# A change to a kernel

A Trainium2 kernel in raw Bass. Each change is traced through the code before it is run; then its result is given, and at the end why.

## The inputs

The reference program's inputs, by name, type and shape:

~~~text
L0_attn_x: float32 [8, 1024, 128]
L0_attn_Qw: float32 [128, 128]
L0_attn_Kw: float32 [128, 128]
L0_attn_Vw: float32 [128, 128]
L0_ffn_Wg: float32 [16, 128]
L0_ffn_bias_corr: float32 [16]
L0_ffn_W1: float32 [16, 64, 128]
L0_ffn_W2: float32 [16, 128, 64]
L0_ffn_Ws1: float32 [128, 128]
L0_ffn_Ws2: float32 [128, 128]
~~~

## The kernel

This version passes the check below. Parts that the changes do not touch are left out, as marked.

~~~python
import itertools
from contextlib import ExitStack
import concourse.bass as bass
from concourse import mybir
F32 = mybir.dt.float32
F32R = mybir.dt.float32r
BF16 = mybir.dt.bfloat16
I32 = mybir.dt.int32
ALU = mybir.AluOpType
ACT = mybir.ActivationFunctionType
AX = mybir.AxisListType
P = 128
# ... lines 13 to 22 left out
class FfnSems:
    def __init__(self, sem, tag):
        self.stat = sem(tag + "stat")
        self.var_done = sem(tag + "var_done")
        self.rstd_done = sem(tag + "rstd_done")
        self.shift_done = sem(tag + "shift_done")
# ... lines 29 to 35 left out
        self.sig_done = sem(tag + "sig_done")
# ... lines 37 to 44 left out
        self.wT_done = sem(tag + "wT_done")
# ... lines 46 to 54 left out
        self.res_done = sem(tag + "res_done")
class AttentionSems:
    def __init__(self, sem):
# ... lines 58 to 63 stand in the diff
        self.zlo_done = sem("a_zlo_done")
        self.q_done = sem("a_q_done")
        self.qhi_done = sem("a_qhi_done")
        self.qlo_done = sem("a_qlo_done")
# ... lines 68 to 79 stand in the diff
    E, I, _ = W1.shape
    NT = B * S // P
    TG = 4
    GT = TG * P
    NG = NT // TG
    F = E * I + Ws1.shape[0]
    NCH = F // P
    NC = E * I // P
    QT = S // P
    EG = E // N_GRP
    UN = 2
    AHEAD = 4
    HB = 3
    RING = 6
# ... lines 94 to 99 stand in the diff
    out_v = out.rearrange("b (t p) d -> p (b t) d", p=P)
    scratch = nc.dram_tensor("scratch", [2, NG, E, GT], F32, kind="Internal").ap()
    with ExitStack() as ctx:
        def sb(name, shape, dt=F32):
            return ctx.enter_context(nc.sbuf_tensor(name, shape, dt))
        def sem(name):
            return ctx.enter_context(nc.semaphore(name))
        x_sb = sb("x_sb", [P, NT + PADT, D])
        w_raw = sb("w_raw", [P, 2 * NCH * P])
# ... lines 109 to 122 left out
        vw = sb("vw", [P, D])
        bias_bc = sb("bias_bc", [P, E])
        ident = sb("ident", [P, P])
# ... lines 126 to 134 left out
        rstd, wroot = roots[:, 0:TG], roots[:, TG:2 * TG]
# ... lines 136 to 141 stand in the diff
        x_hi = sb("x_hi", [P, UN, GT], F32R)
        x_lo = sb("x_lo", [P, UN, GT], F32R)
# ... lines 144 to 159 left out
        wb = sb("wb", [P, UN, NC, GT])
        s_sb = sb("s_sb", [P, RING, GT])
        shared = sb("shared", [P, PR * S])
        shared_r = sb("shared_r", [P, 2 * RING * GT], F32R)
# ... lines 164 to 166 left out
        oT = sb("oT", [P, GT])
        zn = sb("zn", [P, UN, QT, D])
# ... lines 169 to 171 left out
        q_lo = [x_lo[:].rearrange("p u n -> p (u n)"), shared_r[:, S:2 * S]]
        nmax = sb("nmax", [P, UN, QT])
        rsum = sb("rsum", [P, UN, QT])
# ... lines 175 to 183 stand in the diff
        tr_ps = psum[:, 5, :]
        lg_ps = psum[:, 6, 0:P]
# ... lines 186 to 192 stand in the diff
                ends = itertools.accumulate((TG * E,) * 5 + (TG * N_GRP,) * 2 + (E, 2 * TG, TG))
                cut = [home[:, a:b] for a, b in itertools.pairwise((0, *ends))]
# ... lines 195 to 199 left out
                self.bias = cut[7]
# ... lines 201 to 207 stand in the diff
        x_in = [sem(f"x_in{g}") for g in range(4)]
# ... lines 209 to 215 left out
        FF = [FfnSems(sem, "f0_"), FfnSems(sem, "f1_")]
        AT = AttentionSems(sem)
        def wait(eng, s, value):
            if not (isinstance(value, int) and value <= 0):
                eng.wait_ge(s, value)
        def nothing(step):
# ... lines 222 to 224 left out
        def _(sp):
# ... lines 226 to 232 left out
            for g in range(2, 4):
                sp.dma_start(x_sb[:, TG * g:TG * (g + 1), :], x_v[:, TG * g:TG * (g + 1), :]).then_inc(x_in[g], 16)
            sp.dma_start(x_sb[:, 4 * TG:NT, :], x_v[:, 4 * TG:NT, :]).then_inc(x_rest, 16)
            sp.dma_start(qk_raw[:, 0, :], Qw).then_inc(small_in, 16)
            sp.dma_start(qk_raw[:, 1, :], Kw).then_inc(small_in, 16)
# ... lines 238 to 253 stand in the diff
                        cs = slice(half * NC // 2, (half + 1) * NC // 2)
                        for e in range(P // I):
                            src = scratch[phase, bass.ds(n, 1)].rearrange("n (c e) t -> (n e) c t", e=P // I)[e:e + 1, cs, :]
                            sp.dma_start(wb[e * I:(e + 1) * I, u, cs], src.broadcast_to([I, NC // 2, GT])).then_inc(F.w_loaded[u][half], 16)
# ... lines 258 to 276 stand in the diff
        def _(pool):
            nc.gpsimd.memset(ident[:], 0.0).then_inc(self_done, 1)
# ... lines 279 to 285 left out
            nc.gpsimd.memset(x_sb[:, NT:NT + PADT, :], 0.0).then_inc(const_done, 1)
            def inv_std(S_, n, var, out_, readers):
                pool.wait_ge(S_.var_done, n + 1)
                for r, count in readers:
                    wait(pool, r, count)
# ... lines 291 to 296 stand in the diff
                    wait(pool, F.scw_done, g)
                    nc.gpsimd.tensor_tensor(wroot, wsum, neg_half[:, 0:TG], ALU.pow).then_inc(F.norm_done, 1)
# ... lines 299 to 304 left out
                def x_lo_part(g, u):
                    pool.wait_ge(F.xhi_done, g + 1)
                    nc.gpsimd.tensor_tensor(x_lo[:, u, :], x_f[:, u, :], x_hi[:, u, :].bitcast(F32),
                                            ALU.subtract).then_inc(F.xlo_done, 1)
                def inv(n):
                    inv_std(F, n, var, rstd, [(F.xn_done, n), (F.xn2_done, n)])
                def inv_and_norm_root(g):
# ... lines 312 to 316 left out
                    nc.gpsimd.tensor_tensor(roots[:], powers[:], neg_half[:, 0:2 * TG], ALU.pow).then_inc(F.rstd_done, 1)
                def start():
                    inv(0)
                    inv(1)
                    if F is FF[0]:
# ... lines 322 to 338 stand in the diff
                            j = u * NCH + c
                            if c == 1 and not last:
                                inv_and_norm_root(g)
                            if c == 6 and not last:
# ... lines 343 to 358 stand in the diff
            copy = lambda o, i, scale=1.0: nc.scalar.activation(o, i, ACT.Copy, scale=scale)
            sc.dma_start(w2_raw[:, 0:NC, :].rearrange("h c (j i) -> h (c j) i", i=I),
                         W2.rearrange("e h i -> h e i")).then_inc(w2_in, 16)
            sc.dma_start(w2_raw[:, NC, :], Ws2).then_inc(w2_in, 16)
            sc.wait_ge(const_done, 1)
            nc.scalar.activation(warm[:], neg_half[:], ACT.Sigmoid)
            def normalise(F, g, t):
                if t == 0:
                    sc.wait_ge(F.shift_done, g + 1)
                    wait(sc, F.xnT_done, g)
                ins = nc.scalar.activation(xn[:, t, :], x_sb[:, bass.ds(g * TG + t, 1), :].rearrange("p t d -> p (t d)"),
                                           ACT.Identity, bias=shift[:, t:t + 1], scale=rstd[:, t:t + 1])
                if t == TG // 2 - 1:
                    ins.then_inc(F.xn_done, 1)
                if t == TG - 1:
                    ins.then_inc(F.xn2_done, 1)
            def ffn(F, phase):
# ... lines 376 to 391 left out
                def wT_copy(g, src):
                    sc.wait_ge(F.scwT_done, g + 1)
                    wait(sc, F.w_stored, 16 * g)
                    copy(wT[:], src[0:E * TG, 0:P]).then_inc(F.wT_done, 1)
# ... lines 396 to 435 left out
                def start(k):
                    for n in range(PREP):
                        if k == (1, 3, 9, 16)[n]:
                            first_half(n)
                        if k == (2, 4, 10, 17)[n]:
                            x_copy(n, n % UN, tr_ps)
                        if n < 3 and k == (3, 5, 11)[n]:
                            sigmoid(n, n % UN, tr_ps, by_exp=True)
# ... lines 444 to 450 stand in the diff
                    for u in range(UN):
# ... lines 452 to 470 left out
                def run(first_extra, last_extra):
# ... lines 472 to 478 left out
            def attention(close_ffn, start_ffn, lead_ffn):
                A = AT
                def z_hi_copy(b, u, half, src):
                    sc.wait_ge(A.t_done, 2 * b + half + 1)
                    copy(z_hi[:, u, half * 512:half * 512 + 512], src).then_inc(A.zhi_done, 1)
                def q_hi_copy(b, u, half, src):
# ... lines 485 to 557 stand in the diff
                flat = lambda a, k: a[:, 4 * k:4 * k + 4, :].rearrange("p c n -> p (c n)")
                if w < 2:
                    copy(flat(w1_hi, w), src).then_inc(wt_hi, 1)
# ... lines 561 to 569 left out
            def attention_matrix():
                copy(identb[:], ident[:]).then_inc(m_copied, 1)
                sc.wait_ge(m_done, 1)
                copy(m_f[:], o_ps[1][:, 0:P], scale=float(D) ** -0.5).then_inc(m_copied, 1)
                sc.wait_ge(m_copied, 2)
                copy(m_hi[:], m_f[:]).then_inc(m_hi_done, 1)
            sc.wait_ge(const_done, 4)
# ... lines 577 to 586 stand in the diff
            tt = nc.vector.tensor_tensor
            f32 = lambda ap: ap.bitcast(F32)
            v.wait_ge(const_done, 4)
            nc.vector.memset(cand[:, :, E:E + 4], ABSENT).then_inc(FF[0].stat, 1)
            nc.vector.memset(scw[:, E:, :], 0.0).then_inc(FF[0].stat, 1)
            n_const = 2
            v.wait_ge(FF[0].stat, n_const)
            def weights_lo(w):
                v.wait_ge(wt_hi, w + 1)
                src = wt_ps[w]
# ... lines 597 to 609 left out
            def norm_mean(S_, n, bn_, mv_, tiles, base):
                v.wait_ge(S_.stat, base + n * (2 * tiles) + tiles)
                carry(0)
                for t in range(tiles):
                    nc.vector.bn_aggr(mv_[:, t, :], bn_[:, t, :]).then_inc(S_.stat, 1)
            def norm_eps(S_, n, mv_, tiles, base, out_):
                v.wait_ge(S_.stat, base + (n + 1) * (2 * tiles))
                nc.vector.tensor_scalar(out_, mv_[:, 0:tiles, 1], LN_EPS, None, ALU.add).then_inc(S_.var_done, 1)
            def ffn(F, phase):
# ... lines 619 to 621 left out
                def home(g, beyond):
                    return on_sb if phase == 1 and isinstance(g, int) and g <= beyond else on_ps
# ... lines 624 to 631 left out
                def stats(g, tiles):
                    norm_stats(F, bn, g * TG, tiles)
                def mean(g):
                    wait(v, F.shift_done, g)
                    norm_mean(F, g, bn, home(g, PREP).mv, TG, base)
                    norm_eps(F, g, home(g, PREP).mv, TG, base, var)
                def normalise(g, t):
                    v.wait_ge(F.shift_done, g + 1)
                    wait(v, F.xnT_done, g)
                    ins = nc.vector.tensor_scalar(xn[:, t, :], x_sb[:, bass.ds(g * TG + t, 1), :].rearrange("p t d -> p (t d)"),
                                                  rstd[:, t:t + 1], shift[:, t:t + 1], ALU.mult, ALU.add)
                    if t == TG - 1:
                        ins.then_inc(F.xn2_done, 1)
# ... lines 645 to 652 stand in the diff
                    def after(k):
# ... lines 654 to 869 left out
            def attention(close_ffn, start_ffn, lead_ffn):
                A = AT
                def z_lo_part(b, u, half, src):
                    v.wait_ge(A.zhi_done, 2 * b + half + 1)
                    cs = slice(half * 512, half * 512 + 512)
                    tt(z_lo[:, u, cs], src, f32(z_hi[:, u, cs]), ALU.subtract).then_inc(A.zlo_done, 1)
                def q_lo_part(b, u, half, src):
                    v.wait_ge(A.qhi_done, 2 * b + half + 1)
                    cs = slice(half * 512, half * 512 + 512)
                    tt(q_lo[u][:, cs], src, f32(q_hi[u][:, cs]), ALU.subtract).then_inc(A.qlo_done, 1)
                def row_max(b, t, u):
# ... lines 881 to 908 stand in the diff
                        stats(0, 0)
                    if k == 1:
                        stats(0, 1)
# ... lines 912 to 973 stand in the diff
            opening0()
            begin_attention, run_attention, end_attention = attention(close0, start1, lead1)
            run0(nothing, begin_attention)
# ... lines 977 to 980 left out
        def _(pe):
            mm = nc.tensor.matmul
# ... lines 983 to 986 left out
            def weights_transpose(w):
                dst = wt_ps[w]
# ... lines 989 to 1004 left out
            def ffn(F, phase):
# ... lines 1006 to 1018 left out
                def w_transpose(g, dst, sigmoids=0):
                    pe.wait_ge(F.scw_done, g + 1)
                    wait(pe, F.sig_done, sigmoids)
                    wait(pe, F.wT_done, g)
                    nc.tensor.transpose(dst[:, 0:P], scw[:].rearrange("p e t -> p (e t)"), ident[:]).then_inc(F.scwT_done, 1)
# ... lines 1024 to 1046 left out
                def opening():
# ... lines 1048 to 1072 left out
                    w_transpose(1, wT_ps, sigmoids=3)
                    pe.wait_ge(m_copied, 2)
                    lead(AHEAD - 1)
# ... lines 1076 to 1082 stand in the diff
                    if k == 12:
# ... lines 1084 to 1090 stand in the diff
                    for u in range(UN):
                        g = i * UN + u
                        for c in range(NCH):
# ... lines 1094 to 1105 left out
                            if c == 7 and not last:
                                wait(pe, F.xf_done, g + PREP)
                                wait(pe, F.res_done, g)
                                xn_transpose(g + PREP, tr_ps)
# ... lines 1110 to 1117 stand in the diff
                    body(NG // UN - 1, False, True, last_extra)
                def close():
                    o_transpose(NG - 1, NG + 2)
                return opening, start, lead, run, close
# ... lines 1122 to 1131 stand in the diff
                    cs = slice(half * 512, half * 512 + 512)
                    split3(dst, m_hi[:], m_lo[:], z_hi[:, u, cs], z_lo[:, u, cs]).then_inc(A.q_done, 1)
                def score(b, t, u):
                    if t % HQ == 0:
                        pe.wait_ge(A.qlo_done, 2 * b + t // HQ + 1)
                    wait(pe, A.exp_done, QT * b + t - 1)
                    dst = sc_ps[t % 2]
                    w = (t + 1) * P
                    qs = slice(t * P, (t + 1) * P)
                    for c0 in range(0, w, 512):
                        c1 = min(c0 + 512, w)
# ... lines 1143 to 1246 stand in the diff
            opening0()
            begin_attention, run_attention, end_attention = attention(close0, start1, lead1)
            run0(nothing, begin_attention)
# ... lines 1250 to 1270 left out
~~~

## The check

Each version is built for the chip and then run in the instruction-level simulator with its race detector on. The run must end, and the outputs must be finite and agree with the reference within bounds. A version can fail by a data race, a semaphore race, a deadlock, NaN or inf, wrong values, a read of memory that it has not written, or a refusal by the build. The simulator fills memory that was never written with NaN and refuses most reads of bytes that still belong to an earlier tile.

## Change 1, to the kernel above

~~~diff
--- before.py
+++ after.py
@@ -58,6 +58,7 @@
         self.stat = sem("a_stat")
         self.var_done = sem("a_var_done")
         self.rstd_done = sem("a_rstd_done")
+        self.shift_done = sem("a_shift_done")
         self.zn_done = sem("a_zn_done")
         self.t_done = sem("a_t_done")
         self.zhi_done = sem("a_zhi_done")
@@ -68,12 +69,13 @@
         self.sc_done = sem("a_sc_done")
         self.max_done = sem("a_max_done")
         self.exp_done = sem("a_exp_done")
-        self.tp_done = sem("a_tp_done")
-        self.pT_done = sem("a_pT_done")
-        self.u_done = sem("a_u_done")
+        self.blocks_done = sem("a_blocks_done")
+        self.moved = [sem(f"a_moved{r}") for r in range(4)]
+        self.mixed = sem("a_mixed")
         self.uT_done = sem("a_uT_done")
         self.out_done = sem("a_out_done")
         self.rinv_done = sem("a_rinv_done")
+        self.scaled = sem("a_scaled")
         self.fin_done = sem("a_fin_done")
 def macaron_kernel(nc, x, Qw, Kw, Vw, Wg, bias_corr, W1, W2, Ws1, Ws2, out):
     B, S, D = x.shape
@@ -94,6 +96,10 @@
     WHOLE = (5,)
     PREP = 4
     PR = 4
+    ZHOME = (0, 2, 1, 0, 2, 1, 0, 1)
+    Q = 32
+    NQ = P // Q
+    MOVES = NQ * NQ * 16
     PADT = 3 * TG
     assert D == P and Ws1.shape[0] == P and NCH * UN % RING == 0 and NCH * UN % HB == 0 and NG % UN == 0 and PADT >= QT >= 2 * TG
     x_v = x.rearrange("b (t p) d -> p (b t) d", p=P)
@@ -136,6 +142,7 @@
         a_bn = sb("a_bn", [P, QT, 6])
         a_mv = sb("a_mv", [P, QT, 2])
         a_rstd = sb("a_rstd", [P, QT])
+        a_shift = sb("a_shift", [P, QT])
         shift = sb("shift", [P, TG])
         xn = sb("xn", [P, TG, D])
         x_f = sb("x_f", [P, UN, GT])
@@ -175,9 +182,24 @@
         rinv = sb("rinv", [P, 2, QT // 2])
         prob = shared[:].rearrange("p (r n) -> p r n", r=PR)
         HQ = QT // 2
-        pT = [w_raw[:, 0:HQ * HQ * P].rearrange("p (k q) -> p k q", k=HQ),
-              wb[:, 1].rearrange("p c n -> p (c n)")[:, 0:QT * HQ * P].rearrange("p (k q) -> p k q", k=QT)]
-        uT = s_sb[:, AHEAD:AHEAD + 2, :]
+        HP = QT // 2
+        keys = [2 * r + 2 for r in range(HP)]
+        size = [NQ * n * 2 * Q for n in keys]
+        late = sb("late", [P, size[2]])
+        s_flat = s_sb[:].rearrange("p r n -> p (r n)")
+        wb_flat = wb[:, 1].rearrange("p c n -> p (c n)")
+        r_tail = shared_r[:, 2 * S:2 * S + size[0] + size[1]].bitcast(F32)
+        sent = [s_flat[:, 0:size[0]], s_flat[:, size[0]:size[0] + size[1]], late[:], wb_flat[:, 0:size[3]]]
+        got = [r_tail[:, 0:size[0]], r_tail[:, size[0]:], wb_flat[:, size[3]:size[3] + size[2]], w_raw[:, 0:size[3]]]
+        sent = [ap.rearrange("p (j x) -> p j x", j=NQ) for ap in sent]
+        got = [ap.rearrange("p (i x) -> p i x", i=NQ) for ap in got]
+        z_homes = [zn[:, 0], zn[:, 1], x_f[:].rearrange("p u (t d) -> p (u t) d", d=D)]
+        def z_home(b):
+            return z_homes[ZHOME[b]]
+        def uT(b, half):
+            if half == 0:
+                return wb_flat[:, size[3] + size[2]:size[3] + size[2] + GT]
+            return late[:, 0:GT] if b == B - 1 else s_sb[:, RING - 1, :]
         psum = ctx.enter_context(nc.psum_tensor("psum", [P, 8, 512], F32))
         up_ps = [psum[:, b, :] for b in range(HB)]
         o_ps = [psum[:, 3, :], psum[:, 4, :]]
@@ -186,7 +208,6 @@
         wT_ps = psum[:, 6, P:2 * P]
         v_ps = psum[:, 7, :]
         sc_ps = [psum[:, 0:2, :].rearrange("p a n -> p (a n)"), psum[:, 2:4, :].rearrange("p a n -> p (a n)")]
-        tp_ps = psum[:, 4:6, :].rearrange("p a n -> p (a n)")
         misc_ps = psum[:, 6, :]
         class RouteTiles:
             def __init__(self, home):
@@ -201,7 +222,7 @@
                 self.mv = per_tile(cut[8])
                 self.wsum = cut[9]
         on_sb, on_ps = RouteTiles(rt_sb[:]), RouteTiles(v_ps)
-        q_ps, z_ps = psum[:, 1, :], psum[:, 3, :]
+        half_ps = psum[:, 4, :]
         u_ps = psum[:, 7, :]
         wt_ps = [psum[:, b, :] for b in (0, 1, 3, 4, 2)]
         N_SETS = len(wt_ps)
@@ -238,16 +259,19 @@
             sp.dma_start(vw[:], Vw).then_inc(small_in, 16)
             def ffn(phase):
                 F = FF[phase]
-                def spread(n, u):
+                def keep(n):
                     sp.wait_ge(F.wT_done, n + 1)
                     row = scratch[phase, bass.ds(n, 1)].rearrange("n e (t p) -> (n e t) p", p=P)
                     sp.dma_start(row, wT[:]).then_inc(F.w_stored, 16)
+                def spread(n, u):
                     sp.wait_ge(F.w_stored, 16 * (n + 1))
                     if phase == 1 and isinstance(n, int) and n < UN:
                         if n == 0:
                             sp.wait_ge(FF[0].s_done, NG * NCH)
                         else:
-                            sp.wait_ge(AT.u_done, 2 * B)
+                            sp.wait_ge(AT.mixed, HP * B - 1)
+                            sp.wait_ge(AT.moved[HP - 1], MOVES * B)
+                            sp.wait_ge(AT.out_done, 2 * B - 1)
                     if not (isinstance(n, int) and n < 2):
                         sp.wait_ge(F.s_done, NCH * (n - 2) + NC)
                     for half in range(2):
@@ -258,19 +282,40 @@
                 def store(g):
                     sp.wait_ge(F.res_done, g + 1)
                     sp.dma_start(out_v[:, bass.ds(g * TG, TG), :], x_sb[:, bass.ds(g * TG, TG), :]).then_inc(stored, 16)
-                for n in range(2 * UN):
+                if phase == 1:
+                    last = B - 1
+                    move(last, 0)
+                    move(last, 1)
+                    keep(0)
+                    move(last, 2)
+                    spread(0, 0)
+                    move(last, 3)
+                    keep(1)
+                    spread(1, 1)
+                for n in range(0 if phase == 0 else UN, 2 * UN):
+                    keep(n)
                     spread(n, n % UN)
                     if phase == 1 and n == 2 * UN - 1:
                         store(n - 3)
                 with sp.Fori(2, NG // UN) as i:
                     for u in range(UN):
+                        keep(i * UN + u)
                         spread(i * UN + u, u)
                         if phase == 1:
                             store(i * UN + u - 3)
                 if phase == 1:
                     for g in range(NG - 3, NG):
                         store(g)
+            def move(b, r):
+                sp.wait_ge(AT.blocks_done, QT * b + 2 * r + 2)
+                wait(sp, AT.mixed, HP * (b - 1) + r + 1)
+                for i in range(NQ):
+                    for j in range(NQ):
+                        sp.dma_start(got[r][j * Q:(j + 1) * Q, i], sent[r][i * Q:(i + 1) * Q, j]).then_inc(AT.moved[r], 16)
             ffn(0)
+            for b in range(B - 1):
+                for r in range(HP):
+                    move(b, r)
             ffn(1)
             sp.wait_ge(stored, 16 * NG)
         @block.gpsimd
@@ -291,6 +336,10 @@
                 nc.gpsimd.tensor_tensor(out_, var, neg_half[:, 0:out_.shape[1]], ALU.pow).then_inc(S_.rstd_done, 1)
             def attention_inv(b):
                 inv_std(AT, b, a_mv[:, :, 1], a_rstd[:], [(AT.zn_done, 2 * b)])
+            def finish(b, half):
+                pool.wait_ge(AT.scaled, 2 * b + half + 1)
+                xs = x_sb[:, b * QT + half * HQ:b * QT + (half + 1) * HQ, :].rearrange("p t d -> p (t d)")
+                nc.gpsimd.tensor_tensor(xs, oT[:], xs, ALU.add).then_inc(AT.fin_done, 1)
             def ffn(F):
                 def norm_root(g):
                     pool.wait_ge(F.wsum_done, g + 1)
@@ -322,17 +371,25 @@
                         x_lo_part(0, 0)
                         norm_root(0)
                         inv(2)
+                        x_lo_part(1, 1)
+                        inv(3)
+                        norm_root(1)
                     else:
+                        finish(B - 3, 0)
                         attention_inv(B - 1)
+                        finish(B - 3, 1)
                         inv(2)
                         x_lo_part(0, 0)
                         norm_root(0)
-                    x_lo_part(1, 1)
-                    inv(3)
-                    norm_root(1)
+                        x_lo_part(1, 1)
+                        finish(B - 2, 0)
+                        finish(B - 2, 1)
+                        inv(3)
+                        norm_root(1)
+                        finish(B - 1, 0)
                     for m in range(AHEAD):
                         lo_part(m, m)
-                def body(i, last):
+                def body(i, first, last):
                     for u in range(UN):
                         g = i * UN + u
                         for c in range(NCH):
@@ -343,16 +400,22 @@
                                 x_lo_part(g + 2, u)
                             if last and F is FF[0] and j == 4:
                                 attention_inv(0)
+                            if first and F is FF[1] and j == 5:
+                                finish(B - 1, 1)
                             if not (last and j + AHEAD >= UN * NCH):
                                 lo_part(i * (UN * NCH) + j + AHEAD, (j + AHEAD) % (UN * NCH))
                 start()
-                body(0, False)
+                body(0, True, False)
                 with pool.Fori(1, NG // UN - 1) as i:
-                    body(i, False)
-                body(NG // UN - 1, True)
+                    body(i, False, False)
+                body(NG // UN - 1, False, True)
             ffn(FF[0])
-            with pool.Fori(1, B - 1) as b:
-                attention_inv(b)
+            nc.gpsimd.memset(late[:], 0.0)
+            attention_inv(1)
+            for b in range(1, B - 2):
+                finish(b - 1, 0)
+                attention_inv(b + 1)
+                finish(b - 1, 1)
             ffn(FF[1])
         @block.scalar
         def _(sc):
@@ -444,7 +507,7 @@
                         if n < 2 and k == (8, 9)[n]:
                             x_hi_copy(n, n)
                         if n < 2 and k == (12, 16)[n]:
-                            wT_copy(n, (tr_ps, u_ps)[n])
+                            wT_copy(n, tr_ps[:, n * P:(n + 1) * P])
                 def lead(c):
                     square(c, c)
                 def body(i, first, last, extra):
@@ -485,73 +548,91 @@
                     sc.wait_ge(A.q_done, 2 * b + half + 1)
                     copy(q_hi[u][:, half * 512:half * 512 + 512], src).then_inc(A.qhi_done, 1)
                 def uT_copy(b, half):
-                    sc.wait_ge(A.u_done, 2 * b + half + 1)
+                    sc.wait_ge(A.mixed, HP * b + 2 * half + 2)
                     wait(sc, A.out_done, 2 * (b - 1) + half + 1)
-                    copy(uT[:, half, :], u_ps).then_inc(A.uT_done, 1)
+                    copy(uT(b, half), u_ps).then_inc(A.uT_done, 1)
                 def exp(b, t, u):
                     m = QT * b + t
                     sc.wait_ge(A.max_done, m + 1)
-                    wait(sc, A.tp_done, m + 1 - PR)
+                    wait(sc, A.blocks_done, m + 1 - PR)
                     w = (t + 1) * P
                     nc.scalar.activation(prob[:, t % PR, 0:w], sc_ps[t % 2][:, 0:w], ACT.Exp, bias=nmax[:, u, t:t + 1],
                                          accum_out=rsum[:, u, t:t + 1]).then_inc(A.exp_done, 1)
-                def pT_copy(b, t):
-                    m = QT * b + t
-                    half, q0 = t // HQ, (t % HQ) * P
-                    sc.wait_ge(A.tp_done, m + 1)
-                    if t % HQ == 0:
-                        wait(sc, A.u_done, 2 * (b - 1) + half + 1)
-                    copy(pT[half][:, 0:t + 1, q0:q0 + P],
-                         tp_ps[:, 0:(t + 1) * P].rearrange("p (k q) -> p k q", q=P)).then_inc(A.pT_done, 1)
+                def normalise_z(b, half):
+                    sc.wait_ge(A.shift_done, b + 1)
+                    earlier = [o for o in range(b) if ZHOME[o] == ZHOME[b]]
+                    if earlier:
+                        sc.wait_ge(A.mixed, HP * (earlier[-1] + 1))
+                    for t in range(half * HQ, (half + 1) * HQ):
+                        ins = nc.scalar.activation(z_home(b)[:, t, :], x_sb[:, b * QT + t, :], ACT.Identity,
+                                                   bias=a_shift[:, t:t + 1], scale=a_rstd[:, t:t + 1])
+                    ins.then_inc(A.zn_done, 1)
+                def scale_out(b, half):
+                    sc.wait_ge(A.out_done, 2 * b + half + 1)
+                    sc.wait_ge(A.rinv_done, 2 * b + half + 1)
+                    wait(sc, A.fin_done, 2 * b + half)
+                    src = (misc_ps, half_ps)[half]
+                    for t in range(HQ):
+                        ins = copy(oT[:, t * P:(t + 1) * P], src[:, t * P:(t + 1) * P], scale=rinv[:, half, t:t + 1])
+                    ins.then_inc(A.scaled, 1)
                 def begin(k):
+                    if k == 7:
+                        normalise_z(0, 0)
+                    if k == 8:
+                        normalise_z(0, 1)
                     if k == 10:
                         z_hi_copy(0, 0, 0, misc_ps)
                     if k == 13:
                         z_hi_copy(0, 0, 1, u_ps)
                     if k == 16:
                         q_hi_copy(0, 0, 0, misc_ps)
-                def body(i, first, last):
-                    for u in range(UN):
-                        b = i * UN + u
-                        old = not (first and u == 0)
-                        new = not (last and u == UN - 1)
-                        for t in range(QT):
-                            if t == 0 and not old:
-                                close_ffn()
-                            if t >= 2:
-                                pT_copy(b, t - 2)
-                            elif old:
-                                pT_copy(b - 1, QT + t - 2)
-                            if t == 7 and new:
-                                q_hi_copy(b + 1, 1 - u, 0, misc_ps)
-                            exp(b, t, u)
-                            if t == (3 if old else 2):
-                                q_hi_copy(b, u, 1, q_ps)
-                            if t == 3 and old:
-                                uT_copy(b - 1, 1)
-                            if t == 0 and old:
-                                uT_copy(b - 1, 0)
-                            if t == 1 and old:
-                                z_hi_copy(b, u, 1, z_ps)
-                            if t == 5 and new:
-                                z_hi_copy(b + 1, 1 - u, 0, misc_ps)
-                            if last:
-                                start_ffn(u * QT + t)
+                def body(b, u, old, new, last):
+                    for t in range(QT):
+                        if t == 0 and not old:
+                            close_ffn()
+                        if t == 5 and old:
+                            uT_copy(b - 1, 1)
+                        if t == 7 and new:
+                            q_hi_copy(b + 1, 1 - u, 0, misc_ps)
+                        exp(b, t, u)
+                        if t == 0 and old:
+                            uT_copy(b - 1, 0)
+                        if t == 1 and old:
+                            z_hi_copy(b, u, 1, half_ps)
+                        if t == 2 and old:
+                            scale_out(b - 1, 0)
+                        if t == 3:
+                            q_hi_copy(b, u, 1, half_ps)
+                        if t == 4 and new:
+                            normalise_z(b + 1, 0)
+                        if t == 5 and new:
+                            z_hi_copy(b + 1, 1 - u, 0, misc_ps)
+                            normalise_z(b + 1, 1)
+                        if t == 6 and old:
+                            scale_out(b - 1, 1)
+                        if last:
+                            start_ffn(u * QT + t)
                 def run():
-                    body(0, True, False)
-                    with sc.Fori(1, B // UN - 1) as i:
-                        body(i, False, False)
-                    body(B // UN - 1, False, True)
+                    for b in range(B):
+                        body(b, b % UN, b > 0, b < B - 1, b >= B - UN)
                     uT_copy(B - 1, 0)
-                    pT_copy(B - 1, QT - 2)
-                    pT_copy(B - 1, QT - 1)
                     start_ffn(16)
-                    for c in range(AHEAD - 1):
+                    sc.wait_ge(A.blocks_done, QT * B - 2)
+                    lead_ffn(0)
+                    scale_out(B - 1, 0)
+                    for c in range(1, AHEAD - 1):
                         lead_ffn(c)
-                    uT_copy(B - 1, 1)
                     start_ffn(17)
+                    sc.wait_ge(A.blocks_done, QT * B)
                     lead_ffn(AHEAD - 1)
-                return begin, run
+                def end(k):
+                    if k == 3:
+                        uT_copy(B - 1, 1)
+                    if k == 5:
+                        scale_out(B - 1, 1)
+                    if k == 8:
+                        sc.wait_ge(A.fin_done, 2 * B)
+                return begin, run, end
             def weights_hi(w):
                 sc.wait_ge(wt_done, w + 1)
                 src = wt_ps[w]
@@ -577,10 +658,10 @@
             opening0, _, _, run0, close0 = ffn(FF[0], 0)
             _, start1, lead1, run1, close1 = ffn(FF[1], 1)
             opening0()
-            begin_attention, run_attention = attention(close0, start1, lead1)
+            begin_attention, run_attention, end_attention = attention(close0, start1, lead1)
             run0(nothing, begin_attention)
             run_attention()
-            run1(nothing, nothing)
+            run1(end_attention, nothing)
             close1()
         @block.vector
         def _(v):
@@ -645,8 +726,8 @@
                 def route(g, u, part):
                     done = [sum(STEPS[:part])]
                     score = scores[:, u]
-                    T = home(g, PREP - 2)
-                    first_on_ps = PREP - 1 if phase == 1 else 0
+                    T = home(g, PREP - 1)
+                    first_on_ps = PREP if phase == 1 else 0
                     def do(ins):
                         ins.then_inc(F.route, 1)
                         done[0] += 1
@@ -881,28 +962,28 @@
                     v.wait_ge(A.sc_done, QT * b + t + 1)
                     nc.vector.tensor_reduce(nmax[:, u, t:t + 1], sc_ps[t % 2][:, 0:(t + 1) * P], AX.X, ALU.max,
                                             negate=True).then_inc(A.max_done, 1)
+                def transpose_blocks(b, t):
+                    v.wait_ge(A.exp_done, QT * b + t + 1)
+                    r = t // 2
+                    wait(v, A.moved[r], MOVES * b)
+                    to = sent[r].rearrange("p j (k t q) -> p k j t q", t=2, q=Q)[:, 0:t + 1, :, t % 2, :]
+                    nc.vector.transpose(to, prob[:, t % PR, 0:(t + 1) * P].rearrange("p (k j q) -> p k j q", j=NQ, q=Q)
+                                        ).then_inc(A.blocks_done, 1)
                 def stats(b, half):
                     norm_stats(A, a_bn, b * QT, range(half * HQ, (half + 1) * HQ))
                 def mean(b):
+                    wait(v, A.shift_done, b)
+                    norm_mean(A, b, a_bn, a_mv, QT, 0)
+                def eps(b):
+                    norm_eps(A, b, a_mv, QT, 0, a_mv[:, :, 1])
+                def z_shift(b):
+                    v.wait_ge(A.rstd_done, b + 1)
                     wait(v, A.zn_done, 2 * b)
-                    norm_mean(A, b, a_bn, a_mv, QT, 0)
-                def normalise(b, u, half):
-                    v.wait_ge(A.rstd_done, b + 1)
-                    wait(v, A.u_done, 2 * (b - 1))
-                    for t in range(half * HQ, (half + 1) * HQ):
-                        ins = nc.vector.tensor_scalar(zn[:, u, t, :], x_sb[:, bass.ds(b * QT + t, 1), :].rearrange("p t d -> p (t d)"),
-                                                      a_mv[:, t, 0:1], a_rstd[:, t:t + 1], ALU.subtract, ALU.mult)
-                    ins.then_inc(A.zn_done, 1)
-                def finish(b, u, half):
+                    nc.vector.scalar_tensor_tensor(a_shift[:], a_mv[:, :, 0], -1.0, a_rstd[:], ALU.mult, ALU.mult).then_inc(A.shift_done, 1)
+                def sum_inverse(b, u, half):
                     v.wait_ge(A.exp_done, QT * b + (half + 1) * HQ)
+                    wait(v, A.scaled, 2 * (b - 1) + half + 1)
                     nc.vector.reciprocal(rinv[:, half, :], rsum[:, u, half * HQ:(half + 1) * HQ]).then_inc(A.rinv_done, 1)
-                    v.wait_ge(A.out_done, 2 * b + half + 1)
-                    v.wait_ge(A.rinv_done, 2 * b + half + 1)
-                    for t in range(HQ):
-                        xs = x_sb[:, bass.ds(b * QT + half * HQ + t, 1), :].rearrange("p t d -> p (t d)")
-                        ins = nc.vector.scalar_tensor_tensor(xs, misc_ps[:, t * P:(t + 1) * P], rinv[:, half, t:t + 1], xs,
-                                                             ALU.mult, ALU.add)
-                    ins.then_inc(A.fin_done, 1)
                 def begin(k):
                     if k == 0:
                         v.wait_ge(FF[0].res_done, S // GT)
@@ -912,62 +993,60 @@
                     if k == 2:
                         mean(0)
                     if k == 3:
-                        norm_eps(A, 0, a_mv, QT, 0, a_mv[:, :, 1])
-                    if k == 7:
-                        normalise(0, 0, 0)
-                    if k == 9:
-                        normalise(0, 0, 1)
+                        eps(0)
+                    if k == 6:
+                        z_shift(0)
                     if k == 11:
                         z_lo_part(0, 0, 0, misc_ps)
                     if k == 14:
                         z_lo_part(0, 0, 1, u_ps)
                     if k == 17:
                         q_lo_part(0, 0, 0, misc_ps)
-                def body(i, first, last):
-                    for u in range(UN):
-                        b = i * UN + u
-                        old = not (first and u == 0)
-                        new = not (last and u == UN - 1)
-                        for t in range(QT):
-                            if t == 5 and old:
-                                finish(b - 1, 1 - u, 1)
-                            row_max(b, t, u)
-                            if t == 0 and not old:
-                                close_ffn()
-                                v.wait_ge(FF[0].res_done, NG)
-                            if t < 2 and new:
-                                stats(b + 1, t)
-                            if t == 2 and old:
-                                z_lo_part(b, u, 1, z_ps)
-                                finish(b - 1, 1 - u, 0)
-                            if t == 2 and new:
-                                mean(b + 1)
-                            if t == 3 and new:
-                                norm_eps(A, b + 1, a_mv, QT, 0, a_mv[:, :, 1])
-                            if t == (3 if old else 2):
-                                q_lo_part(b, u, 1, q_ps)
-                            if t == 3 and new:
-                                normalise(b + 1, 1 - u, 0)
-                            if t == 5 and new:
-                                z_lo_part(b + 1, 1 - u, 0, misc_ps)
-                                normalise(b + 1, 1 - u, 1)
-                            if t == 7 and new:
-                                q_lo_part(b + 1, 1 - u, 0, misc_ps)
-                            if last:
-                                start_ffn(u * QT + t)
+                def body(b, u, old, new, last):
+                    for t in range(QT):
+                        row_max(b, t, u)
+                        if t == 0 and not old:
+                            close_ffn()
+                            v.wait_ge(FF[0].res_done, NG)
+                        if t == 7 and new:
+                            q_lo_part(b + 1, 1 - u, 0, misc_ps)
+                        if t == 2 and old:
+                            z_lo_part(b, u, 1, half_ps)
+                        if t == 3:
+                            q_lo_part(b, u, 1, half_ps)
+                        if t > 0:
+                            transpose_blocks(b, t - 1)
+                        elif old:
+                            transpose_blocks(b - 1, QT - 1)
+                        if t == 1 and old:
+                            sum_inverse(b - 1, 1 - u, 1)
+                        if t < 2 and new:
+                            stats(b + 1, t)
+                        if t == 1 and new:
+                            mean(b + 1)
+                        if t == 2 and new:
+                            eps(b + 1)
+                        if t == 4 and new:
+                            z_shift(b + 1)
+                        if t == 5:
+                            sum_inverse(b, u, 0)
+                        if t == 5 and new:
+                            z_lo_part(b + 1, 1 - u, 0, misc_ps)
+                        if last:
+                            start_ffn(u * QT + t)
                 def run():
-                    body(0, True, False)
-                    with v.Fori(1, B // UN - 1) as i:
-                        body(i, False, False)
-                    body(B // UN - 1, False, True)
-                    b, u = B - 1, (B - 1) % UN
+                    for b in range(B):
+                        body(b, b % UN, b > 0, b < B - 1, b >= B - UN)
+                    transpose_blocks(B - 1, QT - 1)
+                    sum_inverse(B - 1, (B - 1) % UN, 1)
                     start_ffn(16)
-                    finish(b, u, 0)
+                    v.wait_ge(A.moved[0], MOVES * B)
+                    v.wait_ge(A.moved[1], MOVES * B)
                     for c in range(AHEAD):
                         lead_ffn(c)
                 def end(k):
-                    if k == 0:
-                        finish(B - 1, (B - 1) % UN, 1)
+                    if k == 8:
+                        v.wait_ge(A.uT_done, 2 * B)
                 return begin, run, end
             opening0, _, _, run0, close0 = ffn(FF[0], 0)
             _, start1, lead1, run1, close1 = ffn(FF[1], 1)
@@ -1076,7 +1155,8 @@
                 def start(k):
                     for n in range(PREP):
                         if k == (2, 4, 10, 17)[n]:
-                            pe.wait_ge(*((AT.pT_done, QT * (B - 2)), (F.sig_done, 1), (AT.pT_done, QT * (B - 1)), (AT.pT_done, QT * B))[n])
+                            if n > 0:
+                                pe.wait_ge(*((F.sig_done, 1), (F.sig_done, 2), (F.wT_done, 2))[n - 1])
                             xn_transpose(n, tr_ps)
                         if n < 3 and k == (3, 5, 11)[n]:
                             logits(n, n % UN, tr_ps)
@@ -1084,7 +1164,7 @@
                         pe.wait_ge(F.sig_done, 3)
                         w_transpose(0, tr_ps)
                     if k == 16:
-                        w_transpose(1, u_ps)
+                        w_transpose(1, tr_ps[:, P:2 * P])
                 def lead(c):
                     up(0, c, c, c, 0)
                 def body(i, first, last, extra):
@@ -1110,8 +1190,6 @@
                             down(g, c, m, j, u)
                             extra(j)
                 def run(first_extra, last_extra):
-                    if phase == 1:
-                        pe.wait_ge(AT.pT_done, QT * B)
                     body(0, True, False, first_extra)
                     with pe.Fori(1, NG // UN - 1) as i:
                         body(i, False, False, nothing)
@@ -1122,10 +1200,11 @@
             def attention(close_ffn, start_ffn, lead_ffn):
                 A = AT
                 N1 = FF[1]
-                def z_transpose(b, u, half, dst):
+                def z_transpose(b, half, dst):
                     pe.wait_ge(A.zn_done, 2 * b + half + 1)
+                    wait(pe, A.scaled, 2 * (b - 2) + half + 1)
                     for t in range(HQ):
-                        ins = nc.tensor.transpose(dst[:, t * P:(t + 1) * P], zn[:, u, half * HQ + t, :], ident[:])
+                        ins = nc.tensor.transpose(dst[:, t * P:(t + 1) * P], z_home(b)[:, half * HQ + t, :], ident[:])
                     ins.then_inc(A.t_done, 1)
                 def q_product(b, u, half, dst):
                     pe.wait_ge(A.zlo_done, 2 * b + half + 1)
@@ -1143,104 +1222,76 @@
                         ins = split3(dst[:, c0:c1], q_hi[u][:, qs], q_lo[u][:, qs], z_hi[:, u, c0:c1], z_lo[:, u, c0:c1],
                                      stop=(c1 < w))
                     mm(dst[:, t * P:w], identb[:], maskb[:], start=False, stop=True).then_inc(A.sc_done, 1)
-                def prob_transpose(b, t):
-                    m = QT * b + t
-                    pe.wait_ge(A.exp_done, m + 1)
-                    wait(pe, A.pT_done, m)
-                    if t == HQ and isinstance(b, int) and b >= B - 2:
-                        pe.wait_ge(*((N1.sig_done, 2), (N1.wT_done, 1))[b - (B - 2)])
-                    for k in range(t + 1):
-                        ins = nc.tensor.transpose(tp_ps[:, k * P:(k + 1) * P], prob[:, t % PR, k * P:(k + 1) * P], ident[:])
-                    ins.then_inc(A.tp_done, 1)
-                def mix(b, u, half, k0, k1):
-                    last = (half + 1) * HQ
-                    if k0 == 0:
-                        pe.wait_ge(A.pT_done, QT * b + last)
-                        wait(pe, A.uT_done, 2 * b + half)
-                    for k in range(k0, k1):
-                        q0 = max(0, k - half * HQ) * P
-                        ins = mm(u_ps[:, q0:], zn[:, u, k, :], pT[half][:, k, q0:], start=(k == 0), stop=(k == last - 1))
-                    if k1 == last:
-                        ins.then_inc(A.u_done, 1)
+                def mix(b, r):
+                    pe.wait_ge(A.moved[r], MOVES * (b + 1))
+                    if r % 2 == 0:
+                        wait(pe, A.uT_done, 2 * b + r // 2)
+                    to = u_ps[:, r % 2 * 2 * P:(r % 2 + 1) * 2 * P].rearrange("p (t i q) -> p i t q", i=NQ, t=2)
+                    p_ = got[r].rearrange("p i (k t q) -> p k i t q", t=2, q=Q)
+                    for key in range(keys[r]):
+                        t0 = 1 if key == keys[r] - 1 else 0
+                        ins = mm(to[:, :, t0:, :], z_home(b)[:, key, :], p_[:, key, :, t0:, :], start=(key == 0),
+                                 stop=(key == keys[r] - 1))
+                    ins.then_inc(A.mixed, 1)
                 def values(b, half):
                     pe.wait_ge(A.uT_done, 2 * b + half + 1)
-                    if half == 0 and not (isinstance(b, int) and b == B - 1):
-                        pe.wait_ge(A.qlo_done, 2 * b + 3)
-                    else:
-                        pe.wait_ge(A.fin_done, 2 * b + half)
+                    dst = (misc_ps, half_ps)[half]
                     for t in range(HQ):
-                        ins = mm(misc_ps[:, t * P:(t + 1) * P], uT[:, half, t * P:(t + 1) * P], vw[:], start=True, stop=True)
+                        ins = mm(dst[:, t * P:(t + 1) * P], uT(b, half)[:, t * P:(t + 1) * P], vw[:], start=True, stop=True)
                     ins.then_inc(A.out_done, 1)
                 def begin(k):
                     if k == 10:
-                        z_transpose(0, 0, 0, misc_ps)
+                        z_transpose(0, 0, misc_ps)
                     if k == 12:
-                        z_transpose(0, 0, 1, u_ps)
+                        z_transpose(0, 1, u_ps)
                     if k == 15:
                         q_product(0, 0, 0, misc_ps)
-                def body(i, first, last):
-                    for u in range(UN):
-                        b = i * UN + u
-                        old = not (first and u == 0)
-                        new = not (last and u == UN - 1)
-                        for t in range(QT):
-                            if t == 0 and old:
-                                prob_transpose(b - 1, QT - 2)
-                            score(b, t, u)
-                            if t == 7 and new:
-                                q_product(b + 1, 1 - u, 0, misc_ps)
-                            if t == 0 and not old:
-                                close_ffn()
-                            if t == 2 and not old:
-                                pe.wait_ge(FF[0].res_done, NG)
-                            if t >= 2:
-                                prob_transpose(b, t - 2)
-                            elif t == 1 and old:
-                                prob_transpose(b - 1, QT - 1)
-                            if t == 1 and old:
-                                values(b - 1, 0)
-                                pe.wait_ge(A.exp_done, QT * b)
-                                z_transpose(b, u, 1, z_ps)
-                            if t == (3 if old else 2):
-                                pe.wait_ge(A.exp_done, QT * b + 1)
-                                q_product(b, u, 1, q_ps)
-                            if t == 2 and old:
-                                mix(b - 1, 1 - u, 1, 0, HQ)
-                            if t == 3 and old:
-                                mix(b - 1, 1 - u, 1, HQ, QT)
-                            if t == 4 and old:
-                                values(b - 1, 1)
-                            if t == 5 and new:
-                                wait(pe, A.fin_done, 2 * b)
-                                z_transpose(b + 1, 1 - u, 0, misc_ps)
-                            if t == 7:
-                                mix(b, u, 0, 0, HQ)
-                            if last:
-                                start_ffn(u * QT + t)
+                def body(b, u, old, new, last):
+                    for t in range(QT):
+                        score(b, t, u)
+                        if t == 0 and not old:
+                            close_ffn()
+                        if t == 1 and old:
+                            z_transpose(b, 1, half_ps)
+                            values(b - 1, 0)
+                        if t == 3:
+                            q_product(b, u, 1, half_ps)
+                        if t == 3 and old:
+                            mix(b - 1, 2)
+                        if t == 4 and old:
+                            mix(b - 1, 3)
+                        if t == 5 and new:
+                            z_transpose(b + 1, 0, misc_ps)
+                        if t == 5 and old:
+                            values(b - 1, 1)
+                        if t == 7 and new:
+                            q_product(b + 1, 1 - u, 0, misc_ps)
+                        if t == 7:
+                            mix(b, 0)
+                            mix(b, 1)
+                        if last:
+                            start_ffn(u * QT + t)
                 def run():
                     pe.wait_ge(m_ready, 1)
-                    body(0, True, False)
-                    with pe.Fori(1, B // UN - 1) as i:
-                        body(i, False, False)
-                    body(B // UN - 1, False, True)
-                    b, u = B - 1, (B - 1) % UN
-                    prob_transpose(b, QT - 2)
-                    values(b, 0)
+                    for b in range(B):
+                        body(b, b % UN, b > 0, b < B - 1, b >= B - UN)
+                    pe.wait_ge(A.exp_done, QT * B - 1)
+                    lead_ffn(0)
+                    lead_ffn(1)
+                    values(B - 1, 0)
+                    start_ffn(16)
                     pe.wait_ge(A.exp_done, QT * B)
-                    lead_ffn(0)
-                    prob_transpose(b, QT - 1)
-                    start_ffn(16)
-                    for c in range(1, AHEAD - 1):
-                        lead_ffn(c)
-                    pe.wait_ge(N1.wT_done, UN)
-                    mix(b, u, 1, 0, QT)
+                    lead_ffn(2)
+                    mix(B - 1, 2)
                     start_ffn(17)
                     lead_ffn(AHEAD - 1)
                 def end(k):
-                    if k == 0:
+                    if k == 1:
+                        mix(B - 1, 3)
+                    if k == 4:
                         values(B - 1, 1)
-                    if k == 1:
-                        pe.wait_ge(A.fin_done, 2 * B)
+                    if k == 8:
+                        pe.wait_ge(A.scaled, 2 * B)
                 return begin, run, end
             opening0, _, _, run0, close0 = ffn(FF[0], 0)
             _, start1, lead1, run1, close1 = ffn(FF[1], 1)
~~~

### Trace

1. Hunks in order.
- Semaphores: `shift_done`, `blocks_done`, `moved[0..3]`, `mixed` and `scaled` are added. `tp_done`, `pT_done` and `u_done` are removed.
- Constants: `ZHOME`, `Q = 32`, `NQ = 4`, `MOVES = 256`; new `a_shift`.
- `pT` and `uT` are replaced by `sent`, `got`, `late`, `z_homes` and `uT(b, half)`.
- `tp_ps`, `q_ps` and `z_ps` are dropped. `half_ps` is bank 4.
- SP: `keep` is split from `spread`. `move` issues 16 SBUF-to-SBUF DMAs.
- Pool: `finish`, a memset of `late`, and a new order.
- ACT: `wT_copy` reads `tr_ps`. `normalise_z`, `scale_out` and `end` are new, and the loop is unrolled.
- DVE: `home` limit, `transpose_blocks`, `z_shift`, `sum_inverse`.
- PE: new `start` waits, `w_transpose(1)` writes `tr_ps[:, P:2P]`, a `run` wait is dropped, and `mix`, `values` and `z_transpose` are new.

2. Shapes. `sc_ps` is 1024 wide, so QT = 8, S = 1024 and HQ = HP = 4. `ZHOME` has eight entries, so B = 8. `keys` = 2, 4, 6, 8 and `size` = 512, 1024, 1536, 2048.
- `s_flat` has 3072 elements. `sent[0..1]` use 0:1536, and slot 5 is 2560:3072.
- `shared_r` has 6144 elements and `r_tail` is 2048:3584.
- `wb_flat` needs 2048 + 1536 + 512 = 4096, which holds if NC is 8. The old `pT[1]` took the same 4096.
- `late` adds 6 KiB per partition. The other allocations are left out, so no total can be formed.

3. Are all bytes that `move` reads written? `transpose_blocks(b, t)` writes `[:, 0:t + 1, :, t % 2, :]` of `sent[t // 2]`.
- For t = 2r: keys 0..2r at parity 0. For t = 2r + 1: keys 0..2r+1 at parity 1.
- The block (key 2r+1, parity 0) is never written, yet `move` copies all of `sent[r][i*Q:(i+1)*Q, j]`.
- `sent[0..1]` lie in `s_sb` and `sent[3]` in `wb[:, 1]`, both filled by the first FFN. `late` is new, which explains `nc.gpsimd.memset(late[:], 0.0)`.
- `mix` skips the hole with `t0 = 1 if key == keys[r] - 1`, so stale values never reach the sum.

4. Is that memset ordered against later users of `late`? The line carries no `then_inc`. Its first users are DVE `transpose_blocks(0, 4)`, which writes `sent[2]`, and SP `move(0, 2)`, which reads it. Any order must come through a later Pool increment.
- The next Pool instruction is the `tensor_tensor` in `attention_inv(1)`, which increments `rstd_done` to 2.
- DVE, b = 0, t = 4: `transpose_blocks(0, 3)`, then `z_shift(1)` with `v.wait_ge(A.rstd_done, 2)`. At t = 5 comes `transpose_blocks(0, 4)`, the first DVE write of `late`.
- `move(0, 2)` waits for `blocks_done >= 6`, which follows that write.

So a chain exists, and it rests on the memset being complete when the next Pool instruction completes. The Trainium skill, "GPSIMD Engine Reference", states that each core starts the next instruction only after its own share of the previous one, and that an instruction completes when all eight cores have drained their writes. It also warns that consecutive Pool instructions are no barrier between cores. Here each core's memset share precedes its own share of the `pow`, so `rstd_done = 2` covers the memset.

5. `moved` counts. Each `move` adds 16 × 16 = 256 to its own `moved[r]`, and every wait is a whole multiple.
- `move(b, r)` waits for `mixed >= 4(b-1) + r + 1`. `mix(b-1, r)` itself waited for 256·b, so two rounds never share a count.
- `transpose_blocks` waits for `moved[r] >= 256 b` before overwriting `sent[r]`.

6. The `mix` accumulation in bank 7. `mix(b, 0)` writes columns 0:256 with `start` at key 0 and finishes both keys. `mix(b, 1)` then starts on 256:512. The Trainium skill, "PSUM — Partial Sum Buffer", states that a starting matmul clears bits but not data, so the finished first half survives.
- `uT_copy` waits for `mixed >= 4b + 2·half + 2`, which covers both.
- Even r waits for `uT_done >= 2b + r // 2`. `mix(1, 0)` needs 2, from `uT_copy(0, 1)` at ACT b = 1, t = 5. `mix(0, 2)` needs 1. The bank is free in both cases.
- Layout: `got[r][jQ + c, i, k, t, q]` holds key row jQ + c and query iQ + q. This matches `"p (t i q) -> p i t q"`.

7. Bank 6 (`misc_ps`), with waits removed from `values`.
- `values(b-1, 0)` at PE t = 1 overwrites what `q_lo_part(b, u, 0)` read. `score(b, 0)` waited for `qlo_done >= 2b + 1`, which closes it.
- `z_transpose(b+1, 0)` waits for `scaled >= 2b - 1`, raised by `scale_out(b-1, 0)`.
- `q_product(b+1, 0)` waits for `zlo_done`.

8. Bank 4 (`half_ps`).
- `z_transpose(b, 1)` waits for `scaled >= 2b - 2`, from `scale_out(b-2, 1)`, the last reader.
- `values(b-1, 1)` follows `score(b, 4)`, which waited for `qlo_done >= 2b + 2`.
- For b = 0, `q_product(0, 0, 1, half_ps)` writes bank 4, which is `o_ps[1]`. The line `pe.wait_ge(FF[0].res_done, NG)` is gone. DVE runs `close_ffn()` and waits for `res_done >= NG` after `row_max(0, 0)`. `score(0, 3)` waits for `exp_done >= 2`, `exp(0, 1)` needs `row_max(0, 1)`, and that follows the DVE wait. The order survives indirectly.

9. `oT` and `rinv`. `scale_out` waits for `fin_done >= 2b + half` before reusing `oT`. Pool `finish` waits for `scaled`, and `sum_inverse` waits for the earlier `scaled`.
- Cycle test at b = 1: ACT t = 2 `scale_out(0, 0)`, then Pool `finish(0, 0)`, then `attention_inv(2)`. That needs DVE `eps(2)` at t = 2, which feeds `z_shift(2)` at t = 4 and ACT `normalise_z(2, 0)`. No arrow points back.
- DVE `sum_inverse(0, ·, 1)` at t = 1 needs `exp_done >= 8` and `scaled >= 0`.

10. `z_homes`. `normalise_z(3)` reuses home 0 and waits for `mixed >= 4`. `normalise_z(7)` reuses home 1 after b = 5 and needs `mixed >= 24`. That comes from PE b = 6, t = 4, which depends on `exp(6, 2)`, earlier than ACT t = 4.
- Home 2 is `x_f`: b = 1 writes it after `close_ffn`, and `mix(4, 3)` at PE b = 5 reads it last. FFN 1's `x_copy(0)` follows PE `xn_transpose(0)` at b = 6. Its waits are left out.

11. Handover to FFN 1.
- `spread(1, 1)` overwrites `wb[:, 1]` after `mixed >= 31` (`got[2]` read), `moved[3] >= 2048` (`sent[3]` read) and `out_done >= 15` (`uT` half 0 read). All three are covered.
- `uT(7, 1)` in `late[:, 0:512]` waits for `mixed >= 32`, so `move(7, 2)` is done.
- ACT waits for `blocks_done` before `lead_ffn` reuses `shared`, and DVE waits for `moved[0..1]`.
- Pool `lo_part` writes, possibly into `shared_r`, follow `finish(7, 0)`, which follows `mix(7, 1)`.
- The bank 7 routing tiles are guarded by `uT_done >= 16` at k = 8. The bodies of DVE's `lead` and of `up`, `down` and `xn_transpose` are left out.

12. Legality. The DMA patterns take partitions from dim 0 only. DVE transposes 32×32 blocks from SBUF to SBUF, and Pool touches only SBUF. Whether the builder accepts the four-dimensional transpose output or the four-dimensional matmul output, the Trainium skill does not say.

13. Weighing. No printed line gives a certain fault. The riskiest new access is the unsignalled memset of `late`, closed only by `v.wait_ge(A.rstd_done, b + 1)` in `z_shift(1)` through Pool's per-core order. If the detector does not count that order, a data race is met first. The left-out handover lines are the second risk. A pass is forecast, with moderate confidence.

Verdict before the run: it passes the check (chance of passing: 55 in 100).

### Result

The version passed the check.

## Why change 1 passed

A near version read memory that it had not written, or went out of bounds:

~~~text
RuntimeError: Attempt to read data for sbuf tensor late (id: 66) accessed memory that's partially uninitialized
~~~

From that version to this one:

~~~diff
--- before.py
+++ after.py
@@ -411,4 +411,5 @@
                 body(NG // UN - 1, False, True)
             ffn(FF[0])
+            nc.gpsimd.memset(late[:], 0.0)
             attention_inv(1)
             for b in range(1, B - 2):
~~~

The weak spot is `late`, the new tensor behind `sent[2]`. `transpose_blocks` writes `[:, 0:t + 1, :, t % 2, :]`: t = 4 fills keys 0..4 at parity 0, and t = 5 fills keys 0..5 at parity 1. Key 5 at parity 0 gets no transpose, which leaves 4 × 32 = 128 of 1536 elements per partition unwritten. `move` still copies whole slabs, `sent[r][i * Q:(i + 1) * Q, j]`.

The deciding rule comes from the check and the message: a DMA's read of unwritten SBUF bytes is refused even if nothing uses the values. `nc.gpsimd.memset(late[:], 0.0)` fills the hole. The near version lacks only that line and stopped on `late` as "partially uninitialized". The message names no instruction, but the reader is likely `move(0, 2)`.

The other `sent` buffers have the same hole. `sent[3]` lies in `wb[:, 1]`, which `spread` fills. `sent[0..1]` lie in `s_sb`, whose writers are left out. `mix` skips the hole with `t0 = 1`.

The memset has no `then_inc`. DVE's first write of `late` follows `v.wait_ge(A.rstd_done, b + 1)` in `z_shift(1)`, which the next Pool instruction raises. The simulator accepted that order; on the chip it is not run.

The trace in hindsight. Step 3 decided it: it found the unwritten block, saw that `move` copies it, and tied the memset to `late`. Step 4 found the ordering through `rstd_done >= 2`. The pass settles that the detector accepts that chain, and that the builder accepts step 12's transpose and matmul patterns; it settles neither for the chip.

Step 4's claim that the semaphore covers the memset is an inference from per-core order. Three points rested on left-out lines: step 3's filling of `s_sb`, step 10's `x_copy(0)` and step 11's handover. Step 2's space total was never formed, and NC = 8 was assumed.

To carry over. When a DMA copies a whole staging buffer that compute fills only in part, such as a causal triangle, list the blocks nobody writes. For a newly allocated tensor, check that some write covers them and is ordered before the first copy, even if later code skips those values.
